# Completion semaphores for the dense-feature loads, and the act_free accounting at the boundary between the two batch halves

A Trainium2 kernel in raw Bass, reviewed for correctness before it was run.

## The reference

~~~python
import numpy as np
import jax
import jax.numpy as jnp
def _softmax(x, axis=-1):
    return jax.nn.softmax(x, axis=axis)
def _gelu(x):
    return jax.nn.gelu(x, approximate=True)
def _silu(x):
    return jax.nn.silu(x)
def _sigmoid(x):
    return jax.nn.sigmoid(x)
def _layernorm(x, axis=-1, eps=1e-5):
    m = jnp.mean(x, axis=axis, keepdims=True)
    v = jnp.var(x, axis=axis, keepdims=True)
    return (x - m) / jnp.sqrt(v + eps)
def _scatter_add(tgt, idx, src, axis=0):
    return tgt.at[idx].add(src)
def _segment_sum(src, seg, n):
    return jax.ops.segment_sum(src, seg, n)
kernel_name = 'mk_dlrm_tower_d1_rec_b0c5f4'
def setup_inputs(seed: int = 0):
    np.random.seed(seed)
    _w = jnp.asarray
    def _rec_inputs():
        import jax
        import jax.numpy as jnp
        _tk = jax.random.key(seed)
        dense_ctx = jax.random.normal(jax.random.fold_in(_tk, 190), (1024, 16), jnp.float32)
        ids = jnp.stack([jax.random.randint(jax.random.fold_in(_tk, 200 + f), (1024,), 0, v, jnp.int32) for f, v in enumerate([1000, 1000, 10000, 1000, 10000])], axis=1)
        tbl_0 = 0.05 * jax.random.normal(jax.random.fold_in(_tk, 500 + 0), (1000, 1024), jnp.float32)
        tbl_1 = 0.05 * jax.random.normal(jax.random.fold_in(_tk, 500 + 1), (1000, 1024), jnp.float32)
        tbl_2 = 0.05 * jax.random.normal(jax.random.fold_in(_tk, 500 + 2), (10000, 1024), jnp.float32)
        tbl_3 = 0.05 * jax.random.normal(jax.random.fold_in(_tk, 500 + 3), (1000, 1024), jnp.float32)
        tbl_4 = 0.05 * jax.random.normal(jax.random.fold_in(_tk, 500 + 4), (10000, 1024), jnp.float32)
        _rk = jax.random.fold_in(_tk, 7)
        W_top1 = 0.0155946 * jax.random.normal(jax.random.fold_in(_tk, 801), (4112, 512), jnp.float32)
        W_top2 = 0.0441942 * jax.random.normal(jax.random.fold_in(_tk, 802), (512, 256), jnp.float32)
        W_top3 = 0.0625 * jax.random.normal(jax.random.fold_in(_tk, 803), (256, 1), jnp.float32)
        b_top1 = jnp.zeros((512,), jnp.float32)
        b_top2 = jnp.zeros((256,), jnp.float32)
        return dense_ctx, ids, tbl_0, tbl_1, tbl_2, tbl_3, tbl_4, W_top1, b_top1, W_top2, b_top2, W_top3
    dense_ctx, ids, tbl_0, tbl_1, tbl_2, tbl_3, tbl_4, W_top1, b_top1, W_top2, b_top2, W_top3 = _rec_inputs()
    def _L0_rec_setup():
        import jax, jax.numpy as jnp
        import numpy as np
        B, D, H, T, NTE, NSE = (4096, 1024, 1024, 4, 2, 2)
        E = T * NTE + NSE
        K = NTE + NSE
        EXPERT_IN_IDX = np.minimum(np.arange(E) // NTE, T)
        SEL = np.array([[t * NTE + j for j in range(NTE)] + list(range(E - NSE, E)) for t in range(T)])
        def _ple_layer(x, W, b, Gw, Gb, Gsw=None, Gsb=None):
            xe = x[:, EXPERT_IN_IDX, :]
            eo = jax.nn.relu(jnp.einsum('bed,edh->beh', xe, W) + b)
            gates = jax.nn.softmax(jnp.einsum('btd,tdk->btk', x[:, :T, :], Gw) + Gb, axis=-1)
            sel_eo = eo[:, SEL, :]
            task_out = jnp.einsum('btk,btkh->bth', gates, sel_eo)
            if Gsw is None:
                return task_out
            gs = jax.nn.softmax(x[:, T, :] @ Gsw + Gsb, axis=-1)
            shared_out = jnp.einsum('be,beh->bh', gs, eo)
            return jnp.concatenate([task_out, shared_out[:, None, :]], axis=1)
        key = jax.random.key(seed)
        ks = jax.random.split(key, 8)
        s = 0.02
        return {'inputs': jax.random.normal(ks[0], (B, T + 1, D), jnp.float32), 'W0': jax.random.normal(ks[1], (E, D, H), jnp.float32) * s, 'b0': jnp.zeros((E, H), jnp.float32), 'G0w': jax.random.normal(ks[2], (T, D, K), jnp.float32) * s, 'G0b': jnp.zeros((T, K), jnp.float32), 'Gs0w': jax.random.normal(ks[3], (D, E), jnp.float32) * s, 'Gs0b': jnp.zeros((E,), jnp.float32), 'W1': jax.random.normal(ks[4], (E, H, H), jnp.float32) * s, 'b1': jnp.zeros((E, H), jnp.float32), 'G1w': jax.random.normal(ks[5], (T, H, K), jnp.float32) * s, 'G1b': jnp.zeros((T, K), jnp.float32)}
    _L0_rec_all = _L0_rec_setup()
    _L0_rec_in = {k: v for k, v in _L0_rec_all.items() if k in ('W0', 'b0', 'G0w', 'G0b', 'Gs0w', 'Gs0b', 'W1', 'b1', 'G1w', 'G1b', )}
    del _L0_rec_all
    return {
        "dense_ctx": dense_ctx,
        "ids": ids,
        "tbl_0": tbl_0,
        "tbl_1": tbl_1,
        "tbl_2": tbl_2,
        "tbl_3": tbl_3,
        "tbl_4": tbl_4,
        "W_top1": W_top1,
        "b_top1": b_top1,
        "W_top2": W_top2,
        "b_top2": b_top2,
        "W_top3": W_top3,
        "L0_rec_W0": _L0_rec_in["W0"],
        "L0_rec_b0": _L0_rec_in["b0"],
        "L0_rec_G0w": _L0_rec_in["G0w"],
        "L0_rec_G0b": _L0_rec_in["G0b"],
        "L0_rec_Gs0w": _L0_rec_in["Gs0w"],
        "L0_rec_Gs0b": _L0_rec_in["Gs0b"],
        "L0_rec_W1": _L0_rec_in["W1"],
        "L0_rec_b1": _L0_rec_in["b1"],
        "L0_rec_G1w": _L0_rec_in["G1w"],
        "L0_rec_G1b": _L0_rec_in["G1b"],
    }
def reference(dense_ctx, ids, tbl_0, tbl_1, tbl_2, tbl_3, tbl_4, W_top1, b_top1, W_top2, b_top2, W_top3, L0_rec_W0, L0_rec_b0, L0_rec_G0w, L0_rec_G0b, L0_rec_Gs0w, L0_rec_Gs0b, L0_rec_W1, L0_rec_b1, L0_rec_G1w, L0_rec_G1b):
    import jax
    import jax.numpy as jnp
    def _L0_rec_ref(inputs, W0, b0, G0w, G0b, Gs0w, Gs0b, W1, b1, G1w, G1b):
        import jax, jax.numpy as jnp
        import numpy as np
        B, D, H, T, NTE, NSE = (4096, 1024, 1024, 4, 2, 2)
        E = T * NTE + NSE
        K = NTE + NSE
        EXPERT_IN_IDX = np.minimum(np.arange(E) // NTE, T)
        SEL = np.array([[t * NTE + j for j in range(NTE)] + list(range(E - NSE, E)) for t in range(T)])
        def _ple_layer(x, W, b, Gw, Gb, Gsw=None, Gsb=None):
            xe = x[:, EXPERT_IN_IDX, :]
            eo = jax.nn.relu(jnp.einsum('bed,edh->beh', xe, W) + b)
            gates = jax.nn.softmax(jnp.einsum('btd,tdk->btk', x[:, :T, :], Gw) + Gb, axis=-1)
            sel_eo = eo[:, SEL, :]
            task_out = jnp.einsum('btk,btkh->bth', gates, sel_eo)
            if Gsw is None:
                return task_out
            gs = jax.nn.softmax(x[:, T, :] @ Gsw + Gsb, axis=-1)
            shared_out = jnp.einsum('be,beh->bh', gs, eo)
            return jnp.concatenate([task_out, shared_out[:, None, :]], axis=1)
        h = _ple_layer(inputs, W0, b0, G0w, G0b, Gs0w, Gs0b)
        return _ple_layer(h, W1, b1, G1w, G1b)
    e = jnp.stack([tbl_0[ids[:, 0]], tbl_1[ids[:, 1]], tbl_2[ids[:, 2]], tbl_3[ids[:, 3]], tbl_4[ids[:, 4]]], axis=1)
    z = _L0_rec_ref(e, L0_rec_W0, L0_rec_b0, L0_rec_G0w, L0_rec_G0b, L0_rec_Gs0w, L0_rec_Gs0b, L0_rec_W1, L0_rec_b1, L0_rec_G1w, L0_rec_G1b)
    z = z.reshape(z.shape[0], -1)
    h = jnp.concatenate([z, dense_ctx], axis=1)
    h = jnp.maximum(h @ W_top1 + b_top1, 0.0)
    h = jnp.maximum(h @ W_top2 + b_top2, 0.0)
    y = h @ W_top3
    return y
_drawn_inputs = setup_inputs
def setup_inputs(seed=0):
    import zlib
    import numpy as np
    out = dict(_drawn_inputs(seed))
    spreads = {'b_top1': (0.0, 0.1),
     'b_top2': (0.0, 0.1),
     'L0_rec_b0': (0.0, 0.1),
     'L0_rec_G0b': (0.0, 0.8),
     'L0_rec_Gs0b': (0.0, 0.8),
     'L0_rec_b1': (0.0, 0.1),
     'L0_rec_G1b': (0.0, 0.8)}
    factors = {'tbl_0': 8.0,
     'tbl_1': 8.0,
     'tbl_2': 8.0,
     'tbl_3': 8.0,
     'tbl_4': 8.0,
     'L0_rec_W0': 5.295,
     'L0_rec_G0w': 8.0,
     'L0_rec_Gs0w': 8.0,
     'L0_rec_G1w': 8.0}
    for name, (base, spread) in spreads.items():
        noise = np.random.default_rng([zlib.crc32(name.encode()), seed]).standard_normal(out[name].shape)
        drawn = base * np.exp(spread * noise) if base else spread * noise
        out[name] = jnp.asarray(drawn.astype(out[name].dtype))
    for name, factor in factors.items():
        out[name] = (out[name] * factor).astype(out[name].dtype)
    return out
~~~

## The kernel before

This version failed with a semaphore race:

~~~text
SemaphoreRace: DVE (I-10191) waits for semaphore $106 dctx_in >= 16, which can be met by SP (I-328) (incremented it to 16) and also by SP (I-332) (incremented it to 32): on hardware the wait may pass after either.
~~~

Parts that the change does not touch are left out, as marked.

~~~python
from contextlib import ExitStack
import numpy as np
import concourse.bass as bass
from concourse import mybir
B, D, T, NE = 1024, 1024, 4, 10
P = 128
HALVES, N = 2, 512
KT = D // P
NBT = N // P
EXPERTS = (8, 9, 0, 1, 2, 3, 4, 5, 6, 7)
DENSE = 16
TOP1, TOP2 = 512, 256
MT1, MT2 = TOP1 // P, TOP2 // P
STEP = 2 * KT
NG = T
LOGIT_ROWS = 66
ONES_ROW = 32
U_SH0, U_T0, U_SH1, U_DENSE = 0, STEP, STEP * (T + 1), STEP * (T + 2)
U_T1 = U_DENSE + 2
U_T1N = U_T1 + STEP
U_TAIL = U_T1N + (T - 1) * (STEP + MT1) + MT1
UNITS = U_TAIL + 2
EUNITS = 2 * STEP * (T + 1)
STEPS = 2 * (T + 1) + T + 1
GATED = 2 * T + 1
PAIRS = 8 * (T + 1) + 8 * T
BCASTS = 2 + 6 * T + 4 * T
GATE_LOADS = 16 + 32 * 2 * T
XBANKS = 2 * 5 * NBT
RAW = 4
def build(nc, ids, dense_t, tbl_0, tbl_1, tbl_2, tbl_3, tbl_4, w0, w1, w_top, w_dense, w_top2, w_top3,
          b0, b1, b_top1, b_top2, gs_w, g_w, g_b, comb_s, comb_t, gs_b, ident_in, out):
    f32, f32r, i32 = mybir.dt.float32, mybir.dt.float32r, mybir.dt.int32
    ALU, ACT, AX = mybir.AluOpType, mybir.ActivationFunctionType, mybir.AxisListType
    tables = (tbl_0, tbl_1, tbl_2, tbl_3, tbl_4)
    ctx = ExitStack()
    with ctx:
        def sb(name, shape, dt=f32):
            return ctx.enter_context(nc.sbuf_tensor(name, shape, dt))
        def bank(name):
            return ctx.enter_context(nc.psum_tensor(name, [P, N], f32))
        def sem(name):
            return ctx.enter_context(nc.semaphore(name))
# ... lines 44 to 47 left out
        eo_b = sb("eo_b", [P, 4, N])
        raw = sb("raw", [P, RAW, KT * P])
        w_hi = sb("w_hi", [P, 2, KT * P], f32r)
        w_lo = sb("w_lo", [P, 2, KT * P], f32r)
        gate_b = sb("gate_b", [P, 6, N])
        prod = sb("prod", [P, 2, N])
        gw_raw = sb("gw_raw", [P, KT * NE])
        gw = sb("gw", [P, KT, LOGIT_ROWS], f32r)
        logit_t = sb("logit_t", [ONES_ROW + 1, N])
        gate_t = gw[0:12, :, :].rearrange("p k n -> p (k n)")[:, 0:N]
        comb_sh = sb("comb_sh", [ONES_ROW + 1, NE])
        comb_tk = sb("comb_tk", [ONES_ROW + 1, NG])
        lg = sb("lg", [P, NBT, NE])
        mx = sb("mx", [P, NBT])
        rs = sb("rs", [P, NBT])
        gsh = sb("gsh", [P, NBT, NE])
        g6 = sb("g6", [P, NBT, 6])
        g6r = sb("g6r", [P, NBT, 6], f32r)
        g12 = sb("g12", [P, NBT, 12])
        pick = sb("pick", [12, 6], f32r)
        ident = sb("ident", [P, P])
        idx = sb("idx", [P, 5 * HALVES * NBT], i32)
        bias0 = sb("bias0", [P, NE * KT])
        bias1 = sb("bias1", [P, NE * KT])
        bias_t1 = sb("bias_t1", [P, MT1])
        bias_t2 = sb("bias_t2", [P, MT2])
        w3 = sb("w3", [P, MT2])
        main = [bank(f"main{i}") for i in range(2)]
        gps = [bank(f"gps{i}") for i in range(2)]
        top = [bank(f"top{i}") for i in range(MT1)]
        consts_in = sem("consts_in")
        idx_in = sem("idx_in")
        raw_in = [sem(f"raw_in{i}") for i in range(RAW)]
        dctx_in = sem("dctx_in")
        gw_in = sem("gw_in")
        x_in = [sem(f"x_in{i}") for i in range(2)]
        y_out = sem("y_out")
        hi_split = sem("hi_split")
        lo_split = sem("lo_split")
        act_hi_rdy = sem("act_hi_rdy")
        act_lo_rdy = sem("act_lo_rdy")
        act_free = sem("act_free")
        unit_done = sem("unit_done")
        evac_done = sem("evac_done")
        xt_done = sem("xt_done")
        x_evac = sem("x_evac")
        pair_done = sem("pair_done")
        sh_done = sem("sh_done")
        gw_rdy = sem("gw_rdy")
        gw_step = sem("gw_step")
        logit_done = sem("logit_done")
        logit_evac = sem("logit_evac")
        lt_done = sem("lt_done")
        shift_rdy = sem("shift_rdy")
        exp_rdy = sem("exp_rdy")
        g12_rdy = sem("g12_rdy")
        gt_done = sem("gt_done")
        gt_evac = sem("gt_evac")
        bc_done = sem("bc_done")
        gb_rdy = sem("gb_rdy")
        chain = sem("chain")
        h1_rdy = sem("h1_rdy")
        t2_done = sem("t2_done")
# ... lines 111 to 118 left out
        def _(sp):
            def unit(src, i, slot, U, parts=P, cols=KT * P):
                if not isinstance(U, int) or U >= RAW:
                    sp.wait_ge(hi_split, U - RAW + 1)
                    sp.wait_ge(lo_split, U - RAW + 1)
                sp.dma_start(raw[0:parts, slot, 0:cols],
                             src[bass.ds(i, 1), 0:parts, :].rearrange("a p n -> p (a n)"))\
                    .then_inc(raw_in[slot], 16)
            def stream(src, first, count, U, off, start=0):
                with sp.Fori(start, count // RAW) as i:
                    for c in range(RAW):
                        unit(src, first + i * RAW + c, (off + c) % RAW, U + i * RAW + c)
            def gate_load(g, q):
                sp.wait_ge(gw_rdy, q)
                sp.wait_ge(lt_done, q)
                sp.dma_start(gw_raw[:, 0:KT * NG], g_w[bass.ds(g, 1), :, :].rearrange("a p n -> p (a n)"))\
                    .then_inc(gw_in, 16)
                sp.dma_start(comb_tk[ONES_ROW:ONES_ROW + 1, :], g_b[bass.ds(g, 1), :]).then_inc(gw_in, 16)
            def gated_stream(src, first, U, off, g, q, start=0):
                stream(src, first, STEP // 2, U, off, start)
                gate_load(g, q)
                stream(src, first + STEP // 2, STEP // 2, U + STEP // 2, off)
            sp.dma_start(idx[:, :], ids).then_inc(idx_in, 16)
            sp.dma_start(ident[:, :], ident_in).then_inc(consts_in, 16)
            for h in range(HALVES):
                base, gated = h * UNITS, h * GATED
                if h:
                    sp.wait_ge(gw_rdy, gated)
                sp.dma_start(gw_raw[:, :], gs_w).then_inc(gw_in, 16)
                if h == 0:
                    for c in range(RAW):
                        unit(w0, c, c, c)
                    for dst, src in ((bias0, b0), (bias1, b1), (bias_t1, b_top1), (bias_t2, b_top2), (w3, w_top3)):
                        sp.dma_start(dst[:, :], src).then_inc(consts_in, 16)
                    sp.dma_start(comb_sh[0:ONES_ROW, :], comb_s).then_inc(consts_in, 16)
                    sp.dma_start(comb_sh[ONES_ROW:ONES_ROW + 1, :], gs_b).then_inc(consts_in, 16)
                    sp.dma_start(comb_tk[0:ONES_ROW, :], comb_t).then_inc(consts_in, 16)
                gated_stream(w0, 0, base, 0, 0, gated + 1, start=1 if h == 0 else 0)
                with sp.Fori(0, T) as t:
                    gated_stream(w0, STEP + t * STEP, base + U_T0 + t * STEP, 0, t + 1, gated + 2 + t)
                stream(w1, 0, STEP, base + U_SH1, 0)
                for d in range(2):
                    slot = (U_DENSE + d) % RAW
                    unit(w_dense, d, slot, base + U_DENSE + d, parts=DENSE, cols=MT1 // 2 * P)
                    sp.dma_start(raw[0:DENSE, slot, N:2 * N], dense_t[:, h * N:(h + 1) * N]).then_inc(dctx_in, 16)
                off = U_T1 % RAW
                gated_stream(w1, STEP, base + U_T1, off, T + 1, gated + T + 2)
                with sp.Fori(0, T - 2) as t:
                    gated_stream(w1, 2 * STEP + t * STEP, base + U_T1N + t * (STEP + MT1), off, T + 2 + t,
                                 gated + T + 3 + t)
                    stream(w_top, t * MT1, MT1, base + U_T1N + STEP + t * (STEP + MT1), off)
                late = base + U_T1N + (T - 2) * (STEP + MT1)
                stream(w1, STEP * T, STEP, late, off)
                stream(w_top, (T - 2) * MT1, MT1, late + STEP, off)
                stream(w_top, (T - 1) * MT1, MT1, late + STEP + MT1, off)
                for d in range(2):
                    unit(w_top2, d, (U_TAIL + d) % RAW, base + U_TAIL + d, cols=2 * TOP2)
                sp.wait_ge(y_rdy, h + 1)
                sp.dma_start(out[h:h + 1, :], logit_t[0:1, :]).then_inc(y_out, 16)
            sp.wait_ge(y_out, 16 * HALVES)
        @block.gpsimd
        def _(pool):
            pool.wait_ge(idx_in, 16)
            for h in range(HALVES):
                if h:
                    pool.wait_ge(pair_done, h * PAIRS)
                for g in range(5 * NBT):
                    t, bt = rows(g)
                    if g >= 2:
                        pool.wait_ge(xt_done, h * XBANKS + 2 * (g - 1))
                    c = (t * HALVES + h) * NBT + bt
                    pool.indirect_dma_start(
                        eo_b[:, 2 * (g % 2):2 * (g % 2) + 2, :].rearrange("p a n -> p (a n)"), None,
                        tables[t], bass.IndirectOffsetOnAxis(ap=idx[:, c:c + 1], axis=0)).then_inc(x_in[g % 2], 16)
        @block.tensor
        def _(pe):
            def three(dst, lhs_hi, lhs_lo, rhs_hi, rhs_lo, start, stop):
                nc.tensor.matmul(dst, lhs_hi, rhs_hi, start=start, stop=False)
                nc.tensor.matmul(dst, lhs_hi, rhs_lo, start=False, stop=False)
                return nc.tensor.matmul(dst, lhs_lo, rhs_hi, start=False, stop=stop)
            def unit(dst, slot, U, S=None, last=False, start=True, stop=True, between=None):
                pe.wait_ge(hi_split, U + 1)
                pe.wait_ge(lo_split, U + 1)
                for k in range(KT):
# ... lines 203 to 205 left out
                    w = slice(k * P, (k + 1) * P)
                    mm = three(dst[:, :], w_hi[:, slot, w], w_lo[:, slot, w], act_hi[:, k, :], act_lo[:, k, :],
                               start and k == 0, stop and k == KT - 1)
                    if k == KT - 1:
                        mm.then_inc(unit_done, 1)
                    elif last:
                        mm.then_inc(act_free, 1)
                    if between:
                        between(k)
# ... lines 215 to 218 left out
            def logits(Q):
                def emit(k):
# ... lines 221 to 224 left out
                    nc.tensor.matmul(gps[0][0:LOGIT_ROWS, :], gw[:, k, :], act_hi[:, k, :],
                                     start=(k == 0), stop=False, skip_group_check=True)
                    mm = nc.tensor.matmul(gps[0][0:LOGIT_ROWS, :], gw[:, k, :], act_lo[:, k, :],
                                          start=False, stop=(k == KT - 1), skip_group_check=True)
                    if k == KT - 1:
                        mm.then_inc(logit_done, 1)
                return emit
            def turn_logits(Q, R, shared):
                comb, n = (comb_sh, NE) if shared else (comb_tk, NG)
                def emit(k):
# ... lines 235 to 240 left out
                    for bt in range(NBT):
                        mm = nc.tensor.matmul(gps[1][:, bt * n:(bt + 1) * n],
                                              logit_t[:, bt * P:(bt + 1) * P], comb[:, :], start=True, stop=True)
                    mm.then_inc(lt_done, 1)
                return emit
            def gate_row(Q):
                return gate_in_base[0] + Q * 32
            gate_in_base = [0]
            def turn_gates(Q):
                pe.wait_ge(g12_rdy, Q + 1)
                for bt in range(NBT):
                    mm = nc.tensor.matmul(gps[0][0:12, bt * P:(bt + 1) * P], g12[:, bt, :], ident[:, :],
                                          start=True, stop=True)
                mm.then_inc(gt_done, 1)
            def broadcast(Q, R, order, places):
                def emit(k):
# ... lines 257 to 265 left out
            def transposed(h, g, i=None):
                stage, add = g % 2, 0 if i is None else i
                pe.wait_ge(x_in[stage], 16 * (h * (5 * NBT // 2) + g // 2 + 1) + add * 16)
                for j in range(2):
# ... lines 270 to 272 left out
                    for c in range(4):
                        k = 4 * j + c
                        mm = nc.tensor.transpose(
                            top[(2 * g + j) % 4][:, c * P:(c + 1) * P],
                            eo_b[:, 2 * stage + k // 4, (k % 4) * P:(k % 4 + 1) * P], ident[:, :])
                    mm.then_inc(xt_done, 1)
            def gated_step(U, E, S, Q, R, order, shared=0, x=None):
                def rows_after(u, i=None):
# ... lines 281 to 310 left out
            for h in range(HALVES):
                u0, e0, s0, q0, r0 = h * UNITS, h * EUNITS, h * STEPS, h * GATED, h * BCASTS
                gate_in_base[0] = h * GATE_LOADS + 16 - q0 * 32
                for g in range(NBT):
                    transposed(h, g)
                gated_step(u0, e0, s0, q0, r0, [4, 5], shared=h * GATE_LOADS + 16, x=h)
                with pe.Fori(0, T) as t:
                    gated_step(u0 + U_T0 + t * STEP, e0 + STEP + t * STEP, s0 + 1 + t, q0 + 1 + t, r0 + 2 + t * 6,
                               [4, 0, 2, 3, 5, 1])
                u, e = u0 + U_SH1, e0 + (T + 1) * STEP
                expert(0, u, e, S=s0 + T + 1)
                expert(1, u + 1, e + 1)
                with pe.Fori(0, 6) as i:
# ... lines 324 to 328 left out
                for d in range(2):
                    U = u0 + U_DENSE + d
                    pe.wait_ge(hi_split, U + 1)
                    pe.wait_ge(lo_split, U + 1)
                    for c in range(2):
                        w = slice(c * P, (c + 1) * P)
                        mm = three(top[2 * d + c][:, :], w_hi[0:DENSE, d, w], w_lo[0:DENSE, d, w],
                                   w_hi[0:DENSE, d, N:2 * N], w_lo[0:DENSE, d, N:2 * N], True, False)
                    mm.then_inc(unit_done, 1)
                own = [0, 2, 3, 1]
                e, s, q, r = e + STEP, s0 + T + 2, q0 + T + 1, r0 + 2 + 6 * T
                gated_step(u0 + U_T1, e, s, q, r, own)
                e, s, q, r, u = e + STEP, s + 1, q + 1, r + 4, u0 + U_T1N
                with pe.Fori(0, T - 2) as t:
                    gated_step(u + t * (STEP + MT1), e + t * STEP, s + t * 2, q + t, r + t * 4, own)
                    tower(u + STEP + t * (STEP + MT1), s + 1 + t * 2)
                n = T - 2
                u, e, s, q, r = u + n * (STEP + MT1), e + n * STEP, s + 2 * n, q + n, r + 4 * n
                gated_step(u, e, s, q, r, own)
                tower(u + STEP, s + 1)
                tower(u + STEP + MT1, s + 2, stop=True)
                pe.wait_ge(evac_done, (h + 1) * EUNITS)
                for d in range(2):
                    U = u0 + U_TAIL + d
                    pe.wait_ge(hi_split, U + 1)
                    pe.wait_ge(lo_split, U + 1)
                    for c in range(2):
                        k = 2 * d + c
                        pe.wait_ge(act_hi_rdy, (s + 3) * KT + 2 * (k + 1))
                        pe.wait_ge(act_lo_rdy, (s + 3) * KT + 2 * (k + 1))
                        for m in range(MT2):
                            w = slice((c * MT2 + m) * P, (c * MT2 + m + 1) * P)
                            mm = three(main[m][:, :], w_hi[:, d, w], w_lo[:, d, w], act_hi[:, k, :], act_lo[:, k, :],
                                       k == 0, k == MT1 - 1)
                            if k == MT1 - 1 and m == 0:
                                mm.then_inc(t2_done, 1)
                    mm.then_inc(unit_done, 1)
                for k in range(MT2):
                    pe.wait_ge(h2_rdy, h * MT2 + k + 1)
                    mm = nc.tensor.matmul(gps[0][0:1, :], w3[:, k:k + 1], eo_sh[:, MT1 + k, :],
                                          start=(k == 0), stop=(k == MT2 - 1))
                mm.then_inc(y_done, 1)
        @block.scalar
        def _(act):
            def split_hi(U, slot, rawslot, turn, parts=P, free=True):
                act.wait_ge(raw_in[rawslot], 16 + 16 * turn if isinstance(turn, int) else turn * 16 + 16)
                if free:
                    act.wait_ge(unit_done, U - 1)
                nc.scalar.activation(w_hi[0:parts, slot, :], raw[0:parts, rawslot, :], ACT.Copy).then_inc(hi_split, 1)
            def evacuate(src, dst, bias):
                nc.scalar.activation(dst, src, ACT.Relu, bias=bias).then_inc(evac_done, 1)
            def hand_over(S, chunk, ks, U):
                for k in ks:
                    if not isinstance(S, int) or S:
                        if k < KT - 1:
                            act.wait_ge(act_free, (S - 1) * (KT - 1) + k + 1)
                        else:
                            act.wait_ge(unit_done, U)
                    nc.scalar.activation(act_hi[:, bass.ds(k, 1), :], slots[:, bass.ds(chunk + k, 1), :],
                                         ACT.Copy).then_inc(act_hi_rdy, 1)
            def rows_out(h, g):
                t, bt = rows(g)
                for j in range(2):
                    act.wait_ge(xt_done, h * XBANKS + 2 * g + j + 1)
                    nc.scalar.activation(
                        slots[:, t * KT + 4 * j:t * KT + 4 * j + 4, bt * P:(bt + 1) * P],
                        top[(2 * g + j) % 4][:, :].rearrange("p (k b) -> p k b", k=4), ACT.Copy).then_inc(x_evac, 1)
            def gate_copies(R, first, last, order):
                for n in range(first, last):
                    act.wait_ge(bc_done, R + n + 1)
                    nc.scalar.activation(gate_b[:, order[n], :], gps[1 - n % 2][:, :], ACT.Copy).then_inc(gb_rdy, 1)
# ... lines 400 to 451 left out
            def change(U, V, off, dest, bias, S, chunk, x=None, shared=False):
# ... lines 453 to 458 left out
                if shared:
                    for p in range(3):
                        act.wait_ge(sh_done, shared[0] + p)
                        hand_over(S, chunk, (2 * p, 2 * p + 1), U)
                else:
                    hand_over(S, chunk, range(KT), U)
                act.wait_ge(unit_done, U)
                dest_wait(dest, STEP - 1)
                evacuate(main[1][:, :], dest(STEP - 1), bias(STEP - 1))
                if x is not None:
                    rows_out(x, NBT + STEP - 1)
                if shared:
                    act.wait_ge(sh_done, shared[0] + 3)
                    hand_over(S, chunk, (6, 7), U)
                split_hi(U + 1, 1, (off + 1) % RAW, V + (off + 1) // RAW, free=False)
            def tower_slots(U, V, off, S, chunk, Un=None, next_units=True):
                for j in (1, 2):
                    act.wait_ge(unit_done, U + j)
                    split_hi(U + j + 1, (j + 1) % 2, (off + j + 1) % RAW, V + (off + j + 1) // RAW, free=False)
                act.wait_ge(unit_done, U + 3)
                split_hi(U + 4, 0, off, V + 1, free=False)
                if chunk is not None:
                    hand_over(S, chunk, range(KT), U + 4)
                act.wait_ge(unit_done, U + 4)
                split_hi(U + 5, 1, (off + 1) % RAW, V + 1 + (off + 1) // RAW, free=False)
            act.wait_ge(pre_rdy, 1)
            act.wait_ge(consts_in, 16 * 9)
            for h in range(HALVES):
                u0, e0, s0, q0, r0, p0 = h * UNITS, h * EUNITS, h * STEPS, h * GATED, h * BCASTS, h * PAIRS
                v0 = u0 // RAW
                split_hi(u0, 0, 0, v0, free=h > 0)
                split_hi(u0 + 1, 1, 1, v0, free=h > 0)
                if h:
                    act.wait_ge(act_lo_rdy, s0 * KT)
                for g in range(NBT):
                    rows_out(h, g)
                act.wait_ge(x_evac, h * XBANKS + 2 * NBT)
                if h:
                    act.wait_ge(y_done, h)
                hand_over(0, 4 * KT, range(KT), u0)
                dest, bias = shared_dest({0: [(pair_done, p0)]} if h else {}), biases(bias0, 0)
                if h:
                    act.wait_ge(y_out, 16 * h)
                step(u0, v0, 0, e0, s0, dest, bias, (q0, r0, 2 * NE, [4, 5], p0), x=h)
                change(u0 + U_T0, v0 + U_T0 // RAW, 0, dest, bias, s0 + 1, 0, x=h)
                with act.Fori(0, T) as t:
                    U, V = u0 + U_T0 + t * STEP, v0 + U_T0 // RAW + t * (STEP // RAW)
                    S, Pb = s0 + 1 + t, p0 + 8 + t * 8
                    dest, bias = task_dest(t, S, Pb), biases(bias0, STEP + t * STEP)
                    step(U, V, 0, None, S, dest, bias, (q0 + 1 + t, r0 + 2 + t * 6, 2 * NG, [4, 0, 2, 3, 5, 1], Pb))
                    change(U + STEP, V + STEP // RAW, 0, dest, bias, S + 1, (t + 1) * KT,
                           shared=(h * 4 * T + 1 + t * 4,))
                U, V, S = u0 + U_SH1, v0 + U_SH1 // RAW, s0 + T + 1
                dest, bias = shared_dest({0: [(pair_done, p0 + 8 * T + 4)]}), biases(bias1, 0)
                step(U, V, 0, None, S, dest, bias)
                act.wait_ge(unit_done, U + STEP - 1)
                D0 = u0 + U_DENSE
                act.wait_ge(dctx_in, 16 * (2 * h + 1))
                split_hi(D0, 0, 0, D0 // RAW, parts=DENSE, free=False)
                evacuate(main[0][:, :], dest(STEP - 2), bias(STEP - 2))
                hand_over(S + 1, 0, range(KT), U + STEP)
                act.wait_ge(unit_done, D0)
                act.wait_ge(dctx_in, 16 * (2 * h + 2))
                split_hi(D0 + 1, 1, 1, D0 // RAW, parts=DENSE, free=False)
                evacuate(main[1][:, :], dest(STEP - 1), bias(STEP - 1))
                U, V, off = u0 + U_T1, (u0 + U_T1) // RAW, U_T1 % RAW
                act.wait_ge(unit_done, U - 1)
                split_hi(U, 0, off, V, free=False)
                act.wait_ge(unit_done, U)
                split_hi(U + 1, 1, off + 1, V, free=False)
                own = [0, 2, 3, 1]
                S, Pb, Q, R = S + 1, p0 + 8 * (T + 1), q0 + T + 1, r0 + 2 + 6 * T
                dest, bias = task_dest(0, S, Pb), biases(bias1, STEP)
                step(U, V, off, None, S, dest, bias, (Q, R, 2 * NG, own, Pb))
                change(U + STEP, V + STEP // RAW, off, dest, bias, S + 1, KT)
                Un, Vn = u0 + U_T1N, V + STEP // RAW
                both = STEP + MT1
                def task(t, n, Sn, Pn, Qn, Rn, Ut, Vt, last):
                    dest, bias = task_dest(t, Sn, Pn), biases(bias1, STEP + t * STEP)
                    step(Ut, Vt, off, None, Sn, dest, bias, (Qn, Rn, 2 * NG, own, Pn))
                    change(Ut + STEP, Vt + STEP // RAW, off, dest, bias, Sn + 1, (t - 1) * KT)
                    if last:
                        act.wait_ge(pair_done, Pn + 8)
                        tower_slots(Ut + STEP, Vt + STEP // RAW, off, Sn + 2, t * KT)
                    else:
                        tower_slots(Ut + STEP, Vt + STEP // RAW, off, Sn + 2, (t + 1) * KT)
                with act.Fori(0, T - 2) as n:
                    task(n + 1, n, S + 1 + n * 2, Pb + 8 + n * 8, Q + 1 + n, R + 4 + n * 4,
                         Un + n * both, Vn + n * (both // RAW), False)
                n = T - 2
                task(T - 1, n, S + 1 + n * 2, Pb + 8 + n * 8, Q + 1 + n, R + 4 + n * 4,
                     Un + n * both, Vn + n * (both // RAW), True)
                U, V = u0 + U_TAIL - MT1, (u0 + U_TAIL - MT1) // RAW
                tower_slots(U, V, off, None, None)
                s = s0 + STEPS - 1
                for m in range(MT1):
                    nc.scalar.activation(eo_sh[:, m, :], top[m][:, :], ACT.Relu, bias=bias_t1[:, m:m + 1])\
# ... lines 556 to 569 left out
        def _(dve):
# ... lines 571 to 573 left out
            def link(ins):
                links.n += 1
                ins.then_inc(chain, 1)
                dve.wait_ge(chain, links.start + links.n)
            def split_lo(U, slot, rawslot, turn, parts=P):
                dve.wait_ge(raw_in[rawslot], turn * 16 + 16)
                dve.wait_ge(hi_split, U + 1)
                nc.vector.tensor_tensor(w_lo[0:parts, slot, :], raw[0:parts, rawslot, :], w_hi[0:parts, slot, :],
                                        ALU.subtract).then_inc(lo_split, 1)
            def hand_over(S, chunk, ks):
                for k in ks:
                    dve.wait_ge(act_hi_rdy, S * KT + k + 1)
                    nc.vector.tensor_tensor(act_lo[:, bass.ds(k, 1), :], slots[:, bass.ds(chunk + k, 1), :],
                                            act_hi[:, bass.ds(k, 1), :], ALU.subtract).then_inc(act_lo_rdy, 1)
            def split_gates(q_in, Q, n, R):
                dve.wait_ge(gw_in, q_in)
                if not isinstance(Q, int) or Q:
                    dve.wait_ge(logit_done, Q)
                    dve.wait_ge(gb_rdy, R)
                src = gw_raw[:, 0:KT * n].rearrange("p (k n) -> p k n", k=KT)
                nc.vector.tensor_copy(gw[:, :, 0:n], src).then_inc(gw_step, 1)
                dve.wait_ge(gw_step, Q + 1)
                nc.vector.tensor_tensor(gw[:, :, n:2 * n], src, gw[:, :, 0:n], ALU.subtract).then_inc(gw_rdy, 1)
            def softmax(Q, n, shared_at=None):
                t = slice(0, n)
                dve.wait_ge(lt_done, Q + 1)
                ps = gps[1][:, 0:NBT * n].rearrange("p (b n) -> p b n", b=NBT)
                link(nc.vector.tensor_reduce(mx[:, :], ps, AX.X, ALU.max))
                nc.vector.tensor_tensor(lg[:, :, t], ps, mx[:, :, None].broadcast_to([P, NBT, n]),
                                        ALU.subtract).then_inc(shift_rdy, 1)
                dve.wait_ge(exp_rdy, Q + 1)
                link(nc.vector.tensor_reduce(mx[:, :], lg[:, :, t], AX.X, ALU.add))
                link(nc.vector.reciprocal(rs[:, :], mx[:, :]))
# ... lines 607 to 621 left out
            def add(dst, a, signal=None):
# ... lines 623 to 625 left out
                else:
                    ins.then_inc(signal[0], 1)
                    dve.wait_ge(*signal)
            def gating(kind, t, E, R, Pb, shb=None):
                def pair(first, p):
# ... lines 631 to 634 left out
                def ready(u, gates):
                    dve.wait_ge(evac_done, E + u + 2)
                    dve.wait_ge(gb_rdy, R + gates)
                def a_ops(p):
                    done = (pair_done, Pb + p + 1)
                    if kind == "shared":
                        return [lambda: (ready(2 * p, 1), nc.vector.tensor_tensor(
                            pair(4, p), sh(0, p), gate(4), ALU.mult).then_inc(pair_done, 1), dve.wait_ge(*done))]
                    a = pair(t, p)
                    own = [
# ... lines 645 to 681 left out
            def change(U, V, off, S, chunk, ops, shared=False):
                split_lo(U, 0, off, V)
                b2, b3 = ops[1](2), ops[1](3)
                if shared:
                    hand_over(S, chunk, range(0, 4))
                    run(b2[:2])
                    hand_over(S, chunk, (4, 5))
                    run(b3[:2])
                    hand_over(S, chunk, (6, 7))
                    split_lo(U + 1, 1, off + 1, V)
                    run(b2[2:] + b3[2:])
                else:
                    hand_over(S, chunk, range(KT))
                    split_lo(U + 1, 1, off + 1, V)
                    run(b2 + b3)
            def tower_slots(U, V, off, S, chunk):
# ... lines 698 to 700 left out
                if chunk is not None:
                    hand_over(S, chunk, range(KT))
                split_lo(U + 5, 1, (off + 1) % RAW, V + 1 + (off + 1) // RAW)
            def loop_links(i, per):
# ... lines 705 to 712 left out
            nc.vector.memset(g6[:, :, :], 0.0).then_inc(chain, 1)
            links.n = 3
            dve.wait_ge(chain, 3)
            dve.wait_ge(consts_in, 16 * 9)
            link(nc.vector.tensor_tensor(pick[:, :], ident[0:12, 0:6], ident[0:12, 6:12], ALU.add))
            nc.vector.tensor_copy(prod[:, 0, 0:1], ident[:, 0:1]).then_inc(pre_rdy, 1)
            for h in range(HALVES):
                u0, e0, s0, q0, r0, p0 = h * UNITS, h * EUNITS, h * STEPS, h * GATED, h * BCASTS, h * PAIRS
                v0, gin = u0 // RAW, h * GATE_LOADS + 16
                split_gates(gin, q0, NE, r0)
                split_lo(u0, 0, 0, v0)
                split_lo(u0 + 1, 1, 1, v0)
                hand_over(s0, 4 * KT, range(KT))
                ops = gating("shared", 4, e0, r0, p0)
                step(u0, v0, 0, ops, (q0, NE), (gin + 32, q0 + 1, NG, r0 + 2))
                change(u0 + U_T0, v0 + U_T0 // RAW, 0, s0 + 1, 0, ops)
                with dve.Fori(0, T) as t:
                    per = LINKS_L0
                    begun = loop_links(t, per)
                    U, V = u0 + U_T0 + t * STEP, v0 + U_T0 // RAW + t * (STEP // RAW)
                    ops = gating("layer0", t, e0 + STEP + t * STEP, r0 + 2 + t * 6, p0 + 8 + t * 8,
                                 h * 4 * T + t * 4)
                    step(U, V, 0, ops, (q0 + 1 + t, NG, t * 2), (gin + 64 + t * 32, q0 + 2 + t, NG, r0 + 8 + t * 6))
                    change(U + STEP, V + STEP // RAW, 0, s0 + 2 + t, (t + 1) * KT, ops, shared=True)
                end_links(begun, T, per)
                U = u0 + U_SH1
                step(U, U // RAW, 0)
                D0, U, off = u0 + U_DENSE, u0 + U_T1, U_T1 % RAW
                V, S = U // RAW, s0 + T + 2
                dve.wait_ge(dctx_in, 16 * (2 * h + 1))
                split_lo(D0, 0, 0, D0 // RAW, parts=DENSE)
                hand_over(S, 0, range(KT))
                dve.wait_ge(dctx_in, 16 * (2 * h + 2))
                split_lo(D0 + 1, 1, 1, D0 // RAW, parts=DENSE)
                split_lo(U, 0, off, V)
                split_lo(U + 1, 1, off + 1, V)
                E, R, Pb, Q = e0 + (T + 2) * STEP, r0 + 2 + 6 * T, p0 + 8 * (T + 1), q0 + T + 1
                gin = gin + 32 * (T + 2)
                ops = gating("layer1", 0, E, R, Pb)
                step(U, V, off, ops, (Q, NG), (gin, Q + 1, NG, R + 4))
                change(U + STEP, V + STEP // RAW, off, S + 1, KT, ops)
                Un, Vn, both = U + STEP, V + STEP // RAW, STEP + MT1
                def task(t, n, Ut, Vt, last):
                    Sn, Pn = S + 1 + n * 2, Pb + 8 + n * 8
                    ops = gating("layer1", t, E + STEP + n * STEP, R + 4 + n * 4, Pn)
                    split = None if last else (gin + 32 + n * 32, Q + 2 + n, NG, R + 8 + n * 4)
                    step(Ut, Vt, off, ops, (Q + 1 + n, NG), split)
                    change(Ut + STEP, Vt + STEP // RAW, off, Sn + 1, (t - 1) * KT, ops)
                    tower_slots(Ut + STEP, Vt + STEP // RAW, off, Sn + 2, t * KT if last else (t + 1) * KT)
                with dve.Fori(0, T - 2) as n:
                    per = LINKS_L1
                    begun = loop_links(n, per)
                    task(n + 1, n, Un + n * both, Vn + n * (both // RAW), False)
                end_links(begun, T - 2, per)
                n = T - 2
                task(T - 1, n, Un + n * both, Vn + n * (both // RAW), True)
                U = u0 + U_TAIL - MT1
                tower_slots(U, U // RAW, off, None, None)
                s = s0 + STEPS - 1
                for m in range(MT1):
                    dve.wait_ge(act_hi_rdy, s * KT + 2 * (m + 1))
                    nc.vector.tensor_tensor(act_lo[:, m, :], eo_sh[:, m, :], act_hi[:, m, :], ALU.subtract)\
                        .then_inc(act_lo_rdy, 2)
# ... lines 776 to 781 left out
def kernel(dense_ctx, ids, tbl_0, tbl_1, tbl_2, tbl_3, tbl_4, W_top1, b_top1, W_top2, b_top2, W_top3,
# ... lines 783 to 798 left out
    laid = {
        "ids": np.ascontiguousarray(a["ids"].T.reshape(5 * HALVES * NBT, P).T),
        "dense_t": np.ascontiguousarray(a["dense_ctx"].T),
        "tbl_0": a["tbl_0"], "tbl_1": a["tbl_1"], "tbl_2": a["tbl_2"], "tbl_3": a["tbl_3"], "tbl_4": a["tbl_4"],
        "w0": _units(a["L0_rec_W0"][order], KT),
        "w1": _units(a["L0_rec_W1"][order], KT),
        "w_top": _units(w_top1[:T * D].reshape(T, D, TOP1), MT1),
        "w_dense": np.ascontiguousarray(w_top1[T * D:].reshape(DENSE, 2, TOP1 // 2).transpose(1, 0, 2)),
        "w_top2": np.ascontiguousarray(
            a["W_top2"].reshape(2, 2, P, TOP2).transpose(0, 2, 1, 3).reshape(2, P, 2 * TOP2)),
# ... lines 809 to 819 left out
    args = {n: nc.dram_tensor(f"in_{n}", v.shape, mybir.dt.from_np(v.dtype), kind="ExternalInput").ap()
            for n, v in laid.items()}
    y = nc.dram_tensor("y", (HALVES, N), mybir.dt.float32, kind="ExternalOutput").ap()
# ... lines 823 to 826 left out
~~~

## The change

The kernel streams embedding lookups through a two-layer gated expert stack and a three-layer tower, in two batch halves of 512 rows, with hand-placed semaphores. The change gives each of the two dense-feature loads its own completion semaphore, so that ACT and DVE wait for exactly the load they consume. It also makes `act_free` advance by the same amount in every step of a half, the second tower layer included. The first activation hand-over of the second half can then use its global step number `s0`.

~~~diff
--- before.py
+++ after.py
@@ -77,9 +77,9 @@
         top = [bank(f"top{i}") for i in range(MT1)]
         consts_in = sem("consts_in")
         idx_in = sem("idx_in")
         raw_in = [sem(f"raw_in{i}") for i in range(RAW)]
-        dctx_in = sem("dctx_in")
+        dctx_in = [sem(f"dctx_in{i}") for i in range(2)]
         gw_in = sem("gw_in")
         x_in = [sem(f"x_in{i}") for i in range(2)]
         y_out = sem("y_out")
         hi_split = sem("hi_split")
@@ -159,9 +159,10 @@
                 stream(w1, 0, STEP, base + U_SH1, 0)
                 for d in range(2):
                     slot = (U_DENSE + d) % RAW
                     unit(w_dense, d, slot, base + U_DENSE + d, parts=DENSE, cols=MT1 // 2 * P)
-                    sp.dma_start(raw[0:DENSE, slot, N:2 * N], dense_t[:, h * N:(h + 1) * N]).then_inc(dctx_in, 16)
+                    sp.dma_start(raw[0:DENSE, slot, N:2 * N], dense_t[:, h * N:(h + 1) * N])\
+                        .then_inc(dctx_in[d], 16)
                 off = U_T1 % RAW
                 gated_stream(w1, STEP, base + U_T1, off, T + 1, gated + T + 2)
                 with sp.Fori(0, T - 2) as t:
                     gated_stream(w1, 2 * STEP + t * STEP, base + U_T1N + t * (STEP + MT1), off, T + 2 + t,
@@ -366,8 +367,10 @@
                 for k in range(MT2):
                     pe.wait_ge(h2_rdy, h * MT2 + k + 1)
                     mm = nc.tensor.matmul(gps[0][0:1, :], w3[:, k:k + 1], eo_sh[:, MT1 + k, :],
                                           start=(k == 0), stop=(k == MT2 - 1))
+                    if k == 0:
+                        mm.then_inc(act_free, KT - 1)
                 mm.then_inc(y_done, 1)
         @block.scalar
         def _(act):
             def split_hi(U, slot, rawslot, turn, parts=P, free=True):
@@ -494,9 +497,9 @@
                     rows_out(h, g)
                 act.wait_ge(x_evac, h * XBANKS + 2 * NBT)
                 if h:
                     act.wait_ge(y_done, h)
-                hand_over(0, 4 * KT, range(KT), u0)
+                hand_over(s0, 4 * KT, range(KT), u0)
                 dest, bias = shared_dest({0: [(pair_done, p0)]} if h else {}), biases(bias0, 0)
                 if h:
                     act.wait_ge(y_out, 16 * h)
                 step(u0, v0, 0, e0, s0, dest, bias, (q0, r0, 2 * NE, [4, 5], p0), x=h)
@@ -512,14 +515,14 @@
                 dest, bias = shared_dest({0: [(pair_done, p0 + 8 * T + 4)]}), biases(bias1, 0)
                 step(U, V, 0, None, S, dest, bias)
                 act.wait_ge(unit_done, U + STEP - 1)
                 D0 = u0 + U_DENSE
-                act.wait_ge(dctx_in, 16 * (2 * h + 1))
+                act.wait_ge(dctx_in[0], 16 * (h + 1))
                 split_hi(D0, 0, 0, D0 // RAW, parts=DENSE, free=False)
                 evacuate(main[0][:, :], dest(STEP - 2), bias(STEP - 2))
                 hand_over(S + 1, 0, range(KT), U + STEP)
                 act.wait_ge(unit_done, D0)
-                act.wait_ge(dctx_in, 16 * (2 * h + 2))
+                act.wait_ge(dctx_in[1], 16 * (h + 1))
                 split_hi(D0 + 1, 1, 1, D0 // RAW, parts=DENSE, free=False)
                 evacuate(main[1][:, :], dest(STEP - 1), bias(STEP - 1))
                 U, V, off = u0 + U_T1, (u0 + U_T1) // RAW, U_T1 % RAW
                 act.wait_ge(unit_done, U - 1)
@@ -738,12 +741,12 @@
                 U = u0 + U_SH1
                 step(U, U // RAW, 0)
                 D0, U, off = u0 + U_DENSE, u0 + U_T1, U_T1 % RAW
                 V, S = U // RAW, s0 + T + 2
-                dve.wait_ge(dctx_in, 16 * (2 * h + 1))
+                dve.wait_ge(dctx_in[0], 16 * (h + 1))
                 split_lo(D0, 0, 0, D0 // RAW, parts=DENSE)
                 hand_over(S, 0, range(KT))
-                dve.wait_ge(dctx_in, 16 * (2 * h + 2))
+                dve.wait_ge(dctx_in[1], 16 * (h + 1))
                 split_lo(D0 + 1, 1, 1, D0 // RAW, parts=DENSE)
                 split_lo(U, 0, off, V)
                 split_lo(U + 1, 1, off + 1, V)
                 E, R, Pb, Q = e0 + (T + 2) * STEP, r0 + 2 + 6 * T, p0 + 8 * (T + 1), q0 + T + 1
~~~

## The check

The check is the build for the chip, then a run in the instruction-level simulator with its race detector on. The run must end, and the outputs must be finite and agree with the reference within bounds. The ways it can end:

A. it passes
B. a data race: two accesses to the same memory (SBUF, PSUM or DRAM) that nothing orders, a PSUM bank conflict among them
C. a semaphore race: a wait that different increments can meet, or an increment or clear that is not ordered with a wait and can change what the wait sees
D. deadlock or hang: instructions wait on each other for ever, whether the build finds the cycle, the simulator stops, or the run times out
E. NaN or inf turns up in an output or on the way
F. wrong values: finite, but they differ from the reference by more than the check allows
G. a read of memory that was never written or still holds another tile's data, or an access out of bounds
H. the build refuses the kernel: no space, an operand or instruction that the hardware rules do not allow, or a check of the builder such as low-precision accumulation
I. the chip stops the program with an error

## The review, before the run

**Dense loads.** SP issues the `d = 0` and `d = 1` loads without waiting for the first to finish, which is why one shared counter was ambiguous at 16. The Trainium skill's DMA page (DMA: Bandwidth & Descriptors) asks for one semaphore per in-flight slot.
- Now `dctx_in[d]` gets 16 per half, and both readers wait for `16 * (h + 1)`, so 16 and then 32.
- The half-1 load is issued after the `hi_split` and `lo_split` waits in `unit`. Those cover the half-0 readers, so only one increment can meet each wait.
- All four waits and the single increment were converted.
- Raw columns 256:512 are stale but were written by earlier units, and PE does not use them.

**`act_free` counts.** KT-1 = 7 per step.
- In a half, steps 0..13 are experts and towers, giving 98. Step 14 is the second tower layer, which gave none.
- Half 1 starts at S = 15 and waits for 14\*7+k+1 = 99..105. The new `mm.then_inc(act_free, KT - 1)` takes 98 to 105.
- S = 16 then waits for 106..112, which step 15 supplies. Without the bump the count would stop at 105 and ACT would hang.
- For k = 7, ACT waits for `unit_done` >= 180. A half has 96 + 2 + 16 + 3\*20 + 4 + 2 = 180 units, so this is met.
- Only PE increments `act_free`, in order. The carrying matmul has no other increment, because `y_done` sits on k = 1. A compute increment above one already exists in `.then_inc(act_lo_rdy, 2)`.

**Other totals per half.**
- `act_hi_rdy` and `act_lo_rdy`: 14\*8 + 4\*2 = 120 = STEPS\*KT.
- `evac_done`: 160. `pair_done`: 8+32+32 = 72. `gb_rdy`: 2+24+16 = 42.
- `gw_in`: 16 + 8\*32 = 272. DVE's layer-1 value, 16+32\*6 = 208, matches gate 5.
- `raw_in`: 45 turns per slot. U_T1, U_T1N and U_TAIL are all 2 mod 4, matching `off`.

**Gate loads.** Two DMAs share `gw_in`, but each wait needs their sum. The next pair is held by `gw_rdy` and `lt_done`. The earlier run passed these waits in layer 0.

**Reuse at the half boundary.**
- `act_hi`: ACT waits for `y_done`, which follows every tail matmul.
- `act_lo`: DVE waits for the new `act_hi_rdy`.
- `slots`: ACT waits for `act_lo_rdy` >= 120 before `rows_out`.
- `eo_b`: Pool waits for `pair_done` >= 72.
- `eo_sh`: covered by `pair_done` and `y_done`.
- `logit_t`: ACT waits for `y_out`.
- `top` banks: PE has waited for the tail `act_hi_rdy`, which appears to follow ACT's reads of `top[m]`.
- `w_hi`: `unit_done` >= 179 and 180 guard the first two slots.

**PSUM.** The dense matmuls start full-bank groups in `top[0..3]`, the towers accumulate with no new start, and the final tower closes them. The `y` group in `gps[0]` follows `h2_rdy`, which places it after ACT's last gate copies.

**Deadlock.** The last task's `act.wait_ge(pair_done, Pn + 8)` needs DVE's remaining pairs. Those need evacuations and `hi_split` values that ACT has already signalled in `change`. SP's `y_rdy` wait does not block the tail, because the tail weights are issued before it.

**Shapes and numerics.** These are unchanged. The hi/lo split drops only the lo\*lo term, and gates are rebuilt from two parts.

**Least trust.** The previous run stopped at the dense loads of half 0, so layer 1's task experts, the towers and all of half 1 have no evidence in this version. Several of their helper bodies are not shown: `tower`, `task_dest`, the ACT tail, and the `LINKS_L1` accounting. In particular, the count of 98 assumes the final tower's last unit also raises `act_free`. A missed wait there would be a data race or a hang. Nothing visible shows one.

A 0.60, B 0.12, C 0.07, D 0.11, E 0.01, F 0.06, G 0.01, H 0.01, I 0.01

Forecast: A

## The result

The version passed the check.

## Why

Two repairs decide the pass: the dense-load semaphores and the `act_free` total at the boundary between halves.

**Dense loads.** The earlier run failed because one `dctx_in` took 16 from each of two loads, and SP issues the second without waiting for the first to finish. The value 16 could come from either load, and the tool named both SP instructions.

Each load now raises its own semaphore through `.then_inc(dctx_in[d], 16)`. ACT and DVE wait for `16 * (h + 1)`, which is 16 and then 32.

The half-1 load cannot be issued before the half-0 readers have passed. `unit` makes SP wait for `hi_split` and `lo_split` at U - 3. For unit 276 that is 273, far above the 97 and 98 that the half-0 dense splits raise.

A slip in the counts could have hung half 0. With `16 * (2 * h + 2)` left on `dctx_in[1]`, ACT and DVE would wait for 32. SP would issue the second increment only after splits that those two engines had not made.

**`act_free`.** `hand_over` waits for `(S - 1) * (KT - 1) + k + 1`, so each step must supply 7. Steps 0 to 13 of a half use the expert and tower path and supply 98. The second tower layer is step 14 and supplied none before.

The new `mm.then_inc(act_free, KT - 1)` brings half 0 to 105. Step 15, the first of half 1, waits for 99 to 105 and adds 7. Step 16 waits for 106 to 112 and gets them.

Without that line, and with the old argument 0, step 15 would end at 105 and ACT would stop at 106. The earlier version had this gap, but its reported failure concerns half 0. That hang is therefore counted from the code and not run.

The place of the bump is sound. It sits on the first `y` matmul, after every tail matmul that reads `act_hi`, and PE is the only engine shown raising `act_free`.

**The first hand-over of half 1.** The old call passed 0, so the test `if not isinstance(S, int) or S` skipped every wait. ACT already waited on `y_done`, which PE raises after the tail matmuls, so `act_hi` was ordered even then. Passing `s0` alone, without the bump, would have made ACT wait for 99 against a supply of 98. That variant was not run.

For k = 7 the wait is `unit_done` at 180. A half has exactly `UNITS` = 180 units, and the last tail unit raises the final one.

**What the run settles.** The half-1 waits at 99 to 105 come before PE can run step 15 on new activations. Their being met shows that half 0 supplies at least 105, the final tower included. The pass also covers layer 1, the towers and the repeated use of buffers in half 1.

**What it does not settle.** No run has only one of the two repairs. The need for the dense-load repair rests on the tool message, and the need for the `act_free` repair rests on the counts. The new `act_free` waits at `s0` appear redundant beside `y_done`, and no passing run leaves either out. The order of the `top` banks at the boundary depends partly on ACT and PE code that is left out. The pass supports it, but the lines cannot be checked here.

## On a chip

Nothing shown is a run on a chip, so the float32r rounding behind the hi/lo split and the real DMA timing remain untested there. The Trainium skill's PSUM page says that a bank collision on the chip raises an error and that colliding reads mostly return wrong data, so the hand-placed order of the `top` and `gps` banks matters there too.

## The review in hindsight

The review was right. The step that decided it was counting `act_free` over all 15 steps instead of only checking the renamed semaphore. It wrote "Without the bump the count would stop at 105 and ACT would hang". That number holds for the old argument 0. With `s0` and no bump the count would stop at 98, so the `s0` argument needs the matmul line.

It also closed the dense loads with the `hi_split` and `lo_split` waits in `unit`, and it checked all four converted waits. Its main reserve, that the final tower's last unit must raise `act_free`, was a fair doubt about a body left out above. The run resolves it.

The review also wrote "The previous run stopped at the dense loads of half 0". The message shows counts of 16 and 32, which belong to half 0. It does not say how far the other engines had gone.

## What to carry to other kernels

When several DMAs may be in flight together and a wait takes less than their sum, give each in-flight slot its own completion semaphore, and recompute every wait value from the increments that semaphore now receives. The Trainium skill's DMA page gives the rule of one semaphore per in-flight slot, and the earlier run shows the failure when a shared count can be met by either load. Where waits are formulas over a global step number, count what each kind of step supplies, including odd ones such as a tail layer, and carry the sum across the boundary into the next outer trip.
